# A change to a kernel

A Trainium2 kernel in raw Bass. Each change is traced through the code before it is run; then its result is given, and at the end why.

## The inputs

The reference program's inputs, by name, type and shape:

~~~text
x: float32 [2, 2048, 512]
cond_8: float32 [2, 8]
L0_cond_weight: float32 [8, 512, 512]
L0_cond_mask: float32 [512, 512]
L0_cond_bias: float32 [512]
L0_ffn_w_gate: float32 [2048, 512]
L0_ffn_w_up: float32 [2048, 512]
L0_ffn_w_down: float32 [512, 2048]
~~~

## The kernel

This version passes the check below. Parts that the changes do not touch are left out, as marked.

~~~python
from contextlib import ExitStack
import concourse.bass as bass
from concourse import mybir
F32 = mybir.dt.float32
BF16 = mybir.dt.bfloat16
F16 = mybir.dt.float16
ALU = mybir.AluOpType
ACT = mybir.ActivationFunctionType
AX = mybir.AxisListType
P = 128
BATCH, SEQ, HID, INNER, G = 2, 2048, 512, 2048, 8
TILES = BATCH * SEQ // P
HALF = TILES // BATCH
KH = HID // P
CH = INNER // 512
KI = INNER // P
PIECES = 4
T16 = P // G
BLOCKS = P // T16
EARLY = 6
FIRST = 3
XSLOTS = 8
COND_BANKS = 8
LATE = TILES - 2
AHEAD = 12
HSLOTS = 3
QSLOTS = 4
SUM_TILE = (8, 14, 21)
SUM_BANK = (10 % 8, 16 % 8, 23 % 8)
ROUND = 12582912.0
QMAX = 127.0
FLOOR = 1e-5
GATE, UP, MIX = 0, 2, 6
A, B, LAST = 4, 5, (6, 7)
LATE_SLICES = {(0, 1): (0, 0), (0, 3): (0, 1), (1, 0): (0, 2), (1, 1): (0, 3), (1, 3): (1, 0), (2, 0): (1, 1),
               (2, 1): (1, 2), (2, 2): (1, 3)}
PAIRS = HALF - 1
NB = HID // 2
KB = KI // 2
QBUF = 4
LOOP = range(2, 7)
def build(nc, xT, x, y_col, wcond, mask, bias, w_gate, w_up, w_down, out):
    with ExitStack() as ctx:
        def sb(name, shape, dt):
            return ctx.enter_context(nc.sbuf_tensor(name, shape, dt))
        def sem(name):
            return ctx.enter_context(nc.semaphore(name))
        tern_gate = sb("tern_gate", [P, CH, KH, 512], BF16)
        tern_up = sb("tern_up", [P, CH, KH, 512], BF16)
        tern_down = sb("tern_down", [P, KI, HID], F16)
        mask_sb = tern_down[:, :, :].rearrange("p a n -> p (a n)").bitcast(F32).rearrange("p (b k n) -> p b k n", b=BATCH, k=KH)
        w_bot = sb("w_bot", [P, BATCH, KH, HID], F32)
        qT = sb("qT", [P, TILES, KH, P], BF16)
        xT_sb = sb("xT_sb", [P, XSLOTS, KH, P], F32)
        wc = sb("wc", [P, KH, BLOCKS, HID], F32)
        raw_a = wc[:, 0:2].rearrange("p k g n -> p (k g n)").rearrange("p (a n) -> p a n", a=PIECES)
# ... lines 57 to 61 left out
        prod = area[:, 0:4096].rearrange("p (b n) -> p b n", b=2)
        qsum = area[:, 4096:6144].bitcast(F16).rearrange("p (i k n) -> p i k n", i=4, k=KB)
        q2 = area[:, 6144:7168].bitcast(F16)
        silu = area[:, 7168:8192].rearrange("p (b n) -> p b n", b=2)
        post = w_bot[:, :].rearrange("p b k n -> p (b k n)")
        shared = post[:, 0:NB]
        result = sb("result", [P, 2, HID], F32)
        x_res = sb("x_res", [P, 2, HID], F32)
        h_sb = sb("h_sb", [P, HSLOTS, HID], F32)
        q_sb = sb("q_sb", [P, QSLOTS, HID], BF16)
        bias_sb = sb("bias_sb", [P, HID], F32)
        y_sb = sb("y_sb", [P, BATCH], F32)
        fold = sb("fold", [P, T16], F32)
# ... lines 75 to 84 left out
        gate_unit = sb("gate_unit", [P, TILES], F32)
# ... lines 86 to 95 left out
        ps = ctx.enter_context(nc.psum_tensor("ps", [P, 8, 512], F32))
# ... lines 97 to 102 left out
        s_qT = [sem(f"s_qT{i}") for i in range(QSLOTS)]
# ... lines 104 to 122 left out
        tern_done = sem("tern_done")
        cond_psum = sem("cond_psum")
        h_ready = sem("h_ready")
# ... lines 126 to 129 left out
        gate_psum = sem("gate_psum")
        up_psum = sem("up_psum")
        silu_ready = sem("silu_ready")
        prod_ready = sem("prod_ready")
        part_ready = sem("part_ready")
        p_col = sem("p_col")
        p_rounded = sem("p_rounded")
        combo_ready = sem("combo_ready")
        sum_ready = sem("sum_ready")
        shared_copied = sem("shared_copied")
        seed_copied = sem("seed_copied")
        c11_out = sem("c11_out")
        c12_out = sem("c12_out")
# ... lines 143 to 153 left out
        last_ready = sem("last_ready")
        last_rounded = sem("last_rounded")
        raws = [raw_a, raw_b, raw_a]
        abs_out = [tern_gate[:, :].rearrange("p c k n -> p c (k n)"), tern_up[:, :].rearrange("p c k n -> p c (k n)"),
                   tern_down[:, :].rearrange("p (a k) n -> p a (k n)", a=PIECES).bitcast(BF16)]
        terns = [tern_gate[:, :].rearrange("p c k n -> p c (k n)"), tern_up[:, :].rearrange("p c k n -> p c (k n)"),
                 tern_down[:, :].rearrange("p (a k) n -> p a (k n)", a=PIECES)]
        block = ctx.enter_context(nc.Block())
        @block.sync
        def _(sp):
            def load_xT(t):
                if t >= XSLOTS:
                    sp.wait_ge(cond_psum, t - XSLOTS + 1)
                sp.dma_start(xT_sb[:, t % XSLOTS], xT[t]).then_inc(s_xT[t % XSLOTS], 16)
            def load_mask(b, k):
                sp.dma_start(mask_sb[:, b, k], mask[b, :, k]).then_inc(s_mask[b][k], 16)
# ... lines 170 to 173 left out
            def load_raw(m, src, a):
                sp.dma_start(raws[m][:, a], src[a]).then_inc(s_raw[m][a], 16)
# ... lines 176 to 243 left out
            for i in range(2):
                sp.wait_ge(last_ready, i + 1)
                sp.dma_start(out[LATE + i], h_sb[:, i]).then_inc(s_last, 16)
            for par in range(2):
                sp.wait_ge(s_store[par], 16 * PAIRS)
            sp.wait_ge(s_last, 32)
        @block.gpsimd
        def _(pool):
            nc.gpsimd.memset(ident[:, :], 0.0).then_inc(ident_zero, 1)
            pool.wait_ge(ident_zero, 1)
            nc.gpsimd.affine_select(out=ident[:, :], in_=ident[:, :], compare_op=ALU.not_equal, fill=1.0, base=0,
                                    pattern=[[-1, P]], channel_multiplier=1).then_inc(ident_ready, 1)
            nc.gpsimd.memset(ones[:, :], 1.0).then_inc(ones_ready, 1)
            for m in range(3):
                pool.wait_ge(mean_step, 3 * (m + 1))
                for a in range(PIECES):
                    nc.gpsimd.tensor_scalar(raws[m][:, a], raws[m][:, a], w_inv[:, m:m + 1], ROUND, ALU.mult, ALU.add
                                            ).then_inc(scaled, 1)
            b11, b12 = tern_down[:, 0:KB, 0:NB], tern_down[:, 0:KB, NB:HID]
            b21, b22 = tern_down[:, KB:KI, 0:NB], tern_down[:, KB:KI, NB:HID]
            pool.wait_ge(tern_done, 3 * PIECES)
            nc.gpsimd.tensor_tensor(combo[:, 0], b12, b11, ALU.subtract).then_inc(combo_ready, 1)
            nc.gpsimd.tensor_tensor(combo[:, 2], b22, b12, ALU.subtract).then_inc(combo_ready, 1)
            pool.wait_ge(combo_ready, 1)
            nc.gpsimd.tensor_tensor(combo[:, 1], b22, combo[:, 0], ALU.subtract).then_inc(combo_ready, 1)
            pool.wait_ge(combo_ready, 3)
            nc.gpsimd.tensor_tensor(combo[:, 3], b21, combo[:, 1], ALU.subtract).then_inc(combo_ready, 1)
            def unit_of(t):
                pool.wait_ge(p_col, 3 * t + 1)
                nc.gpsimd.tensor_scalar(out_unit[:, t:t + 1], p_max[:, t % 2:t % 2 + 1], up_step[:, t:t + 1], w_mean[:, 2:3],
                                        ALU.mult, ALU.mult).then_inc(unit_done, 1)
            def finish_first(j):
                pool.wait_ge(c11_out, j + 1)
                pool.wait_ge(c12_out, j + 1)
                pool.wait_ge(s_xres[0], 16 * j + 16)
                nc.gpsimd.tensor_tensor(result[:, 0], result[:, 0], x_res[:, 0], ALU.add).then_inc(result_ready, 1)
            def scale_c22(j):
                pool.wait_ge(c22_done, j + 1)
                nc.gpsimd.tensor_scalar(result[:, 1, NB:HID], result[:, 1, NB:HID], out_unit[:, 2 * j + 1:2 * j + 2], 1.0,
                                        ALU.mult, ALU.mult).then_inc(c22_scaled, 1)
            def finish_second(j):
                pool.wait_ge(c21_out, j + 1)
                pool.wait_ge(c22_scaled, j + 1)
                pool.wait_ge(s_xres[1], 16 * j + 16)
                nc.gpsimd.tensor_tensor(result[:, 1], result[:, 1], x_res[:, 1], ALU.add).then_inc(result_ready, 1)
            for t in range(TILES):
                if t >= 5 and t % 2 == 1:
                    finish_second((t - 5) // 2)
                elif t >= 4 and t % 2 == 0:
                    finish_first((t - 4) // 2)
                    scale_c22((t - 4) // 2)
                unit_of(t)
            finish_first(PAIRS - 1)
            scale_c22(PAIRS - 1)
            finish_second(PAIRS - 1)
        @block.scalar
        def _(act):
            def abs_sum_piece(m, a):
                act.wait_ge(s_raw[m][a], 16)
                if m == 2 and a == 0:
                    act.wait_ge(w_bot0_ready, KH)
                    act.wait_ge(w_bot1_ready, KH)
                nc.scalar.activation(abs_out[m][:, a], raws[m][:, a], ACT.Abs, accum_out=abs_sum[:, m, a:a + 1]
                                     ).then_inc(abs_done, 1)
            def cond_round(t):
                slot, q = t % HSLOTS, t % QSLOTS
                act.wait_ge(h_col, 3 * t + 3)
                nc.scalar.activation(h_sb[:, slot], h_sb[:, slot], ACT.Copy, bias=ROUND, scale=h_inv[:, slot:slot + 1]
                                     ).then_inc(h_rounded, 1)
                act.wait_ge(h_rounded, t + 1)
                if t >= QSLOTS:
                    act.wait_ge(s_qT[q], 16 * (t // QSLOTS))
                nc.scalar.activation(q_sb[:, q], h_sb[:, slot], ACT.Copy, bias=-ROUND).then_inc(q_ready, 1)
            def silu_chunk(s, c):
                act.wait_ge(gate_psum, 4 * s + c + 1)
                if isinstance(s, int) and s == 0 and c == 0:
                    act.wait_ge(units_ready, 4)
                if isinstance(s, int) and s == HALF and c == 0:
                    act.wait_ge(units_ready, 8)
                if not (isinstance(s, int) and s == 0 and c < 2):
                    act.wait_ge(prod_ready, 4 * s + c - 1)
                unit = gate_unit[:, s:s + 1] if isinstance(s, int) else gate_unit[:, bass.ds(s, 1)]
                nc.scalar.activation(silu[:, c % 2], ps[:, GATE + c % 2], ACT.Silu, scale=unit).then_inc(silu_ready, 1)
            def round_tile(t, par):
                act.wait_ge(p_col, 3 * t + 3)
                nc.scalar.activation(prod[:, par], prod[:, par], ACT.Copy, bias=ROUND, scale=p_scale[:, par:par + 1]
                                     ).then_inc(p_rounded, 1)
            def convert(t, par, half):
                if t < TILES - 1:
                    act.wait_ge(p_rounded, t + 1)
                else:
                    act.wait_ge(last_rounded, half + 1)
                if t > 0:
                    act.wait_ge(s_q2T[half], 16 * t)
                nc.scalar.activation(q2[:, 1024 * half:1024 * half + 1024], prod[:, par, 1024 * half:1024 * half + 1024],
                                     ACT.Copy, bias=-ROUND).then_inc(q2_ready, 1)
            def copy_shared(j):
                act.wait_ge(down_psum, 7 * j + 1)
                if j > 0:
                    act.wait_ge(c22_done, j)
                nc.scalar.activation(shared, ps[:, A, 0:NB], ACT.Copy).then_inc(shared_copied, 1)
            def copy_seed(j):
                act.wait_ge(down_psum, 7 * j + 2)
                if j > 0:
                    act.wait_ge(c12_out, j)
                nc.scalar.activation(ps[:, B, 0:NB], ps[:, A, 0:NB], ACT.Copy).then_inc(seed_copied, 1)
            def scale_c11(j):
                act.wait_ge(down_psum, 7 * j + 3)
                act.wait_ge(unit_done, 2 * j + 1)
                if j > 0:
                    act.wait_ge(s_store[0], 16 * j)
                nc.scalar.activation(result[:, 0, 0:NB], ps[:, B, 0:NB], ACT.Copy, scale=out_unit[:, 2 * j:2 * j + 1]
                                     ).then_inc(c11_out, 1)
            def scale_c12(j):
                act.wait_ge(down_psum, 7 * j + 5)
                nc.scalar.activation(result[:, 0, NB:HID], ps[:, B, 0:NB], ACT.Copy, scale=out_unit[:, 2 * j:2 * j + 1]
                                     ).then_inc(c12_out, 1)
            def scale_c21(j):
                act.wait_ge(down_psum, 7 * j + 7)
                act.wait_ge(unit_done, 2 * j + 2)
                if j > 0:
                    act.wait_ge(s_store[1], 16 * j)
                nc.scalar.activation(result[:, 1, 0:NB], ps[:, A, 0:NB], ACT.Copy, scale=out_unit[:, 2 * j + 1:2 * j + 2]
                                     ).then_inc(c21_out, 1)
            def odd_step(s):
                j = (s - 3) // 2 if s >= 3 else None
                if s >= 5:
                    scale_c21(j - 1)
                silu_chunk(s, 0)
                silu_chunk(s, 1)
                round_tile(s - 1, 0)
                if j is not None:
                    copy_shared(j)
                silu_chunk(s, 2)
                convert(s - 1, 0, 0)
                if j is not None:
                    copy_seed(j)
                silu_chunk(s, 3)
                convert(s - 1, 0, 1)
                if s == 3:
                    cond_round(LATE + 1)
            def even_step(s):
                j = (s - 4) // 2 if s >= 4 else None
                if j is not None:
                    scale_c11(j)
                silu_chunk(s, 0)
                silu_chunk(s, 1)
                if s > 0:
                    round_tile(s - 1, 1)
                if j is not None:
                    scale_c12(j)
                silu_chunk(s, 2)
                if s > 0:
                    for half in range(2):
                        convert(s - 1, 1, half)
                silu_chunk(s, 3)
                if s == 2:
                    cond_round(LATE)
            for i in range(4):
                nc.scalar.dma_start(wc[:, 0, 2 * i:2 * i + 2], wcond[0, :, 2 * i:2 * i + 2]).then_inc(s_wc[0][i], 16)
            act.wait_ge(s_small, 16)
            nc.scalar.activation(warm[:, :], y_sb[:, 0:1], ACT.Silu)
            act.wait_ge(half_ready, 1)
            for k in range(KH):
                act.wait_ge(mix_psum, 2 * k + 1)
                for b in range(BATCH):
                    nc.scalar.activation(w_bot[:, b, k], ps[:, MIX], ACT.Copy, scale=half_on[:, b:b + 1]
# ... lines 411 to 419 left out
                even_step(s)
                odd_step(s + 1)
            scale_c11(PAIRS - 1)
            convert(TILES - 1, 1, 0)
            scale_c12(PAIRS - 1)
            convert(TILES - 1, 1, 1)
            scale_c21(PAIRS - 1)
        @block.vector
        def _(dve):
            def mix_weights():
# ... lines 430 to 432 left out
                nc.vector.tensor_reduce(half_on[:, :], ident[:, :].rearrange("p (c h m) -> p h c m", h=2, m=T16), AX.XY,
                                        ALU.add).then_inc(half_ready, 1)
                dve.wait_ge(s_small, 16)
                dve.wait_ge(fold_ready, 1)
# ... lines 437 to 493 left out
            def column(tensor, s):
                return tensor[:, s:s + 1] if isinstance(s, int) else tensor[:, bass.ds(s, 1)]
            def add_blocks(j, i, b0, b1):
                first = isinstance(j, int) and j == 0
                a11, a12 = q2T[:, b0, 0:KB], q2T[:, b0, KB:KI]
                a21, a22 = q2T[:, b1, 0:KB], q2T[:, b1, KB:KI]
                if i == 0:
                    for half in range(2):
                        dve.wait_ge(s_q2T[half], 32 * j + 32)
                if not first:
                    dve.wait_ge(down_psum, 7 * j - (6, 3, 1, 2)[i])
                if i in (1, 3):
                    dve.wait_ge(sum_ready, 4 * j + (0, 1, 0, 2)[i])
                in0, in1, op = ((a21, a22, ALU.add), (qsum[:, 0], a11, ALU.subtract), (a11, a21, ALU.subtract),
                                (a12, qsum[:, 1], ALU.subtract))[i]
                nc.vector.tensor_tensor(qsum[:, i], in0, in1, op).then_inc(sum_ready, 1)
            def sum_seed(j):
                dve.wait_ge(down_psum, 7 * j + 4)
                dve.wait_ge(shared_copied, j + 1)
                dve.wait_ge(c11_out, j + 1)
                nc.vector.tensor_tensor(ps[:, B, 0:NB], ps[:, A, 0:NB], shared, ALU.add).then_inc(seed_summed, 1)
            def sum_c22(j):
                first = isinstance(j, int) and j == 0
                dve.wait_ge(down_psum, 7 * j + 6)
                if not first:
                    dve.wait_ge(s_store[1], 16 * j)
                nc.vector.tensor_tensor(result[:, 1, NB:HID], ps[:, A, 0:NB], shared, ALU.add).then_inc(c22_done, 1)
            def finish_last(i):
                dve.wait_ge(plain_psum, 1 + i)
                dve.wait_ge(s_xtail, 32)
                dve.wait_ge(unit_done, TILES)
                nc.vector.scalar_tensor_tensor(out=h_sb[:, i], in0=ps[:, LAST[i]], scalar=column(out_unit, LATE + i),
                                               in1=x_tail[:, i], op0=ALU.mult, op1=ALU.add).then_inc(last_ready, 1)
            def product(s, par, c):
                dve.wait_ge(silu_ready, 4 * s + c + 1)
                dve.wait_ge(up_psum, 4 * s + c + 1)
                if c == 0 and not (isinstance(s, int) and s < 2):
                    dve.wait_ge(q2_ready, 2 * s - 2)
                nc.vector.tensor_tensor(prod[:, par, 512 * c:512 * c + 512], ps[:, UP + c % 2], silu[:, c % 2], ALU.mult
                                        ).then_inc(prod_ready, 1)
            def largest(s, par, i, lo, hi):
                dve.wait_ge(prod_ready, 4 * s + hi)
                nc.vector.tensor_reduce(p_part[:, par, i:i + 1], prod[:, par, 512 * lo:512 * hi], AX.X, ALU.max,
                                        apply_absolute_value=True).then_inc(part_ready, 1)
            def step(s, par, late=None, j=None, b0=0):
                b1 = b0 + 1
                if j is not None and par == 1:
                    add_blocks(j, 0, b0, b1)
                product(s, par, 0)
                if j is not None and par == 0:
                    sum_seed(j)
                    add_blocks(j, 3, b0, b1)
                product(s, par, 1)
                if late is not None:
                    cond_tile(late)
                if j is not None and par == 1:
                    add_blocks(j, 1, b0, b1)
                if j is not None and par == 0:
                    add_blocks(j, 2, b0, b1)
                product(s, par, 2)
                if j is not None and par == 0:
                    sum_c22(j)
                largest(s, par, 0, 0, 3)
                product(s, par, 3)
                largest(s, par, 1, 3, 4)
                if not (isinstance(s, int) and s < 2):
                    dve.wait_ge(unit_done, s - 1)
                dve.wait_ge(part_ready, 2 * s + 2)
                nc.vector.tensor_scalar(p_max[:, par:par + 1], p_part[:, par, 0:1], p_part[:, par, 1:2], column(p_floor, s),
                                        ALU.max, ALU.max).then_inc(p_col, 1)
                dve.wait_ge(p_col, 3 * s + 1)
                nc.vector.reciprocal(p_inv[:, par:par + 1], p_max[:, par:par + 1]).then_inc(p_col, 1)
                dve.wait_ge(p_col, 3 * s + 2)
                nc.vector.tensor_scalar(p_scale[:, par:par + 1], p_inv[:, par:par + 1], QMAX, None, ALU.mult
                                        ).then_inc(p_col, 1)
            def round_last():
                dve.wait_ge(p_col, 3 * TILES)
                for half in range(2):
                    cut = prod[:, 1, 1024 * half:1024 * half + 1024]
                    nc.vector.tensor_scalar(cut, cut, p_scale[:, 1:2], ROUND, ALU.mult, ALU.add).then_inc(last_rounded, 1)
# ... lines 574 to 594 left out
            units(1)
            dve.wait_ge(units_ready, 8)
            for s in range(4, 4 * LOOP[0]):
                step(s, s % 2, j=(s - 4 + s % 2) // 2, b0=(s - 4 + s % 2) % QBUF)
            with dve.Fori(LOOP[0], LOOP[-1] + 1, 1) as u:
                step(4 * u, 0, j=2 * u - 2, b0=0)
                step(4 * u + 1, 1, j=2 * u - 1, b0=2)
                step(4 * u + 2, 0, j=2 * u - 1, b0=2)
                step(4 * u + 3, 1, j=2 * u, b0=0)
            for s in range(4 * LOOP[-1] + 4, TILES):
                step(s, s % 2, j=(s - 4 + s % 2) // 2, b0=(s - 4 + s % 2) % QBUF)
            round_last()
            sum_seed(PAIRS - 1)
            add_blocks(PAIRS - 1, 3, (LATE - 2) % QBUF, (LATE - 1) % QBUF)
# ... lines 609 to 613 left out
        def _(pe):
            def cond_products(t, ks):
                for k in ks:
                    ins = nc.tensor.matmul(ps[:, t % COND_BANKS], xT_sb[:, t % XSLOTS, k], w_bot[:, t // HALF, k],
                                           start=(k == 0), stop=(k == KH - 1))
                    if k == KH - 1:
                        ins.then_inc(cond_psum, 1)
            def mix_products(k):
# ... lines 622 to 624 left out
                for half in range(2):
                    for c in range(4):
                        if half == 0:
                            pe.wait_ge(s_wc[k][c], 16)
                        ins = nc.tensor.matmul(ps[32 * c:32 * c + 32, MIX + half], mix_w[:, T16 * half:T16 * half + 32],
                                               wc[:, k, 2 * c + half], start=True, stop=True)
                    ins.then_inc(mix_psum, 1)
            def early_products(k, tiles):
                pe.wait_ge(w_bot0_ready, k + 1)
                for t in tiles:
                    if k == 0:
                        pe.wait_ge(s_xT[t], 16)
                    cond_products(t, [k])
            def chunk(s, c, slot=None):
                if not (isinstance(s, int) and s == 0 and c < 2):
                    pe.wait_ge(silu_ready, 4 * s + c - 1)
                    pe.wait_ge(prod_ready, 4 * s + c - 1)
                for w, bank, done in ((tern_gate, GATE, gate_psum), (tern_up, UP, up_psum)):
                    for k in range(KH):
                        tile = qT[:, s, k] if slot is None else qT[:, bass.ds(slot, 1), k].rearrange("p a n -> p (a n)")
                        ins = nc.tensor.matmul(ps[:, bank + c % 2], tile, w[:, c, k], start=(k == 0), stop=(k == KH - 1))
                    ins.then_inc(done, 1)
            def down_product(j, i, b0, b1):
                first = isinstance(j, int) and j == 0
                if i == 0 and not first:
                    pe.wait_ge(c21_out, j)
                if i == 1:
                    pe.wait_ge(shared_copied, j + 1)
                if i == 2:
                    pe.wait_ge(seed_copied, j + 1)
                if i == 4:
                    pe.wait_ge(seed_summed, j + 1)
                if i == 6:
                    pe.wait_ge(c22_done, j + 1)
                if i in (1, 2):
                    pe.wait_ge(s_q2T[i - 1], 32 * j + 16)
                if i == 6:
                    pe.wait_ge(s_q2T[1], 32 * j + 32)
                if i in (0, 3, 4, 5):
                    pe.wait_ge(sum_ready, 4 * j + (1, 0, 0, 2, 3, 4)[i])
                bank = (A, A, B, A, B, A, A)[i]
                for k in range(KB):
                    tile, weight = ((qsum[:, 0, k], combo[:, 0, k]), (q2T[:, b0, k], tern_down[:, k, 0:NB]),
                                    (q2T[:, b0, KB + k], tern_down[:, KB + k, 0:NB]), (qsum[:, 1, k], combo[:, 1, k]),
                                    (qsum[:, 3, k], tern_down[:, KB + k, NB:HID]), (qsum[:, 2, k], combo[:, 2, k]),
                                    (q2T[:, b1, KB + k], combo[:, 3, k]))[i]
                    ins = nc.tensor.matmul(ps[:, bank, 0:NB], tile, weight, start=(i < 2 and k == 0), stop=(k == KB - 1),
                                           skip_group_check=(i >= 2))
                ins.then_inc(down_psum, 1)
            def down_plain(t, half):
                pe.wait_ge(s_q2T[half], 16 * t + 16)
                for k in range(KB * half, KB * half + KB):
                    ins = nc.tensor.matmul(ps[:, LAST[t - LATE]], q2T[:, t % QBUF, k], tern_down[:, k], start=(k == 0),
                                           stop=(k == KI - 1))
                if half == 1:
                    ins.then_inc(plain_psum, 1)
# ... lines 681 to 711 left out
            for s in range(3):
# ... lines 713 to 717 left out
                for c in range(CH):
                    if s == 0:
                        pe.wait_ge(tern_done, PIECES + c + 1)
                        if c < 2:
                            pe.wait_ge(h_ready, LATE - 3 + c)
                    chunk(s, c)
                    if (s, c) in LATE_SLICES:
# ... lines 725 to 727 left out
                            pe.wait_ge(s_xT[t % XSLOTS], 16 * (t // XSLOTS + 1))
                        cond_products(t, [k])
            pe.wait_ge(h_ready, LATE)
            def step(s, odd, j, b0, slot=None):
                for c in range(CH):
                    chunk(s, c, slot)
                    if not odd:
                        down_product(j, c + 3, b0, b0 + 1)
                    elif c > 0:
                        down_product(j, c - 1, b0, b0 + 1)
            pe.wait_ge(combo_ready, 4)
            step(3, 1, 0, 0)
            for s in range(4, 4 * LOOP[0]):
                step(s, s % 2, (s - 4 + s % 2) // 2, (s - 4 + s % 2) % QBUF)
            with pe.Fori(LOOP[0], LOOP[-1] + 1, 1) as u:
                step(4 * u, 0, 2 * u - 2, 0, 4 * u)
                step(4 * u + 1, 1, 2 * u - 1, 2, 4 * u + 1)
                step(4 * u + 2, 0, 2 * u - 1, 2, 4 * u + 2)
                step(4 * u + 3, 1, 2 * u, 0, 4 * u + 3)
            for q in range(QSLOTS):
                pe.wait_ge(s_qT[q], 16 * (TILES // QSLOTS))
            for s in range(4 * LOOP[-1] + 4, TILES):
                step(s, s % 2, (s - 4 + s % 2) // 2, (s - 4 + s % 2) % QBUF)
            b0 = (LATE - 2) % QBUF
            down_product(PAIRS - 1, 3, b0, b0 + 1)
            for half in range(2):
                down_plain(LATE, half)
            down_product(PAIRS - 1, 4, b0, b0 + 1)
            down_product(PAIRS - 1, 5, b0, b0 + 1)
            down_plain(LATE + 1, 0)
            down_product(PAIRS - 1, 6, b0, b0 + 1)
            down_plain(LATE + 1, 1)
def kernel(x, cond_8, L0_cond_weight, L0_cond_mask, L0_cond_bias, L0_ffn_w_gate, L0_ffn_w_up, L0_ffn_w_down):
# ... lines 761 to 763 left out
    def a(v):
        return np.ascontiguousarray(v)
# ... lines 766 to 783 left out
    aps = {n: nc.dram_tensor(n, v.shape, mybir.dt.from_np(v.dtype), kind="ExternalInput").ap() for n, v in arrays.items()}
    out = nc.dram_tensor("out", (TILES, P, HID), F32, kind="ExternalOutput").ap()
# ... lines 786 to 789 left out
~~~

## The check

Each version is built for the chip and then run in the instruction-level simulator with its race detector on. The run must end, and the outputs must be finite and agree with the reference within bounds. A version can fail by a data race, a semaphore race, a deadlock, NaN or inf, wrong values, a read of memory that it has not written, or a refusal by the build. The simulator fills memory that was never written with NaN and refuses most reads of bytes that still belong to an earlier tile. The race detector takes semaphore waits and drains, with what follows from them, as order. Queue order serves between TensorE's matmuls and transposes, except in the row-tile case below; on another engine it does not order a compute instruction's write after an earlier compute instruction's read, whatever the distance. It also counts as data races, when nothing orders them, two engines on one PSUM bank and 32-partition quadrant, reads included; two matmuls from different row tiles of one tiling mode into one bank and quadrant; and two Pool instructions in which different Q7 cores both read or both write the same 16 partitions, the cores being counted from each operand's start partition. A wait on an engine's compute instruction covers its earlier compute instructions. Most reads of SBUF or PSUM bytes last written under another tensor's name are refused, padding included.

## Change 1, to the kernel above

~~~diff
--- before.py
+++ after.py
@@ -31,7 +31,11 @@
 QMAX = 127.0
 FLOOR = 1e-5
 GATE, UP, MIX = 0, 2, 6
-A, B, LAST = 4, 5, (6, 7)
+A, B, GA, GB, LAST = 4, 5, 6, 7, (6, 7)
+GFIRST = 2
+GROUPS = HALF - GFIRST
+GSTEP = 2 * GFIRST
+ORDER = (0, 2, 1, 3)
 LATE_SLICES = {(0, 1): (0, 0), (0, 3): (0, 1), (1, 0): (0, 2), (1, 1): (0, 3), (1, 3): (1, 0), (2, 0): (1, 1),
                (2, 1): (1, 2), (2, 2): (1, 3)}
 PAIRS = HALF - 1
@@ -45,12 +49,12 @@
             return ctx.enter_context(nc.sbuf_tensor(name, shape, dt))
         def sem(name):
             return ctx.enter_context(nc.semaphore(name))
-        tern_gate = sb("tern_gate", [P, CH, KH, 512], BF16)
-        tern_up = sb("tern_up", [P, CH, KH, 512], BF16)
+        tern_gate = sb("tern_gate", [P, CH, KH, 512], F16)
+        tern_up = sb("tern_up", [P, CH, KH, 512], F16)
         tern_down = sb("tern_down", [P, KI, HID], F16)
         mask_sb = tern_down[:, :, :].rearrange("p a n -> p (a n)").bitcast(F32).rearrange("p (b k n) -> p b k n", b=BATCH, k=KH)
         w_bot = sb("w_bot", [P, BATCH, KH, HID], F32)
-        qT = sb("qT", [P, TILES, KH, P], BF16)
+        qT = sb("qT", [P, TILES, KH, P], F16)
         xT_sb = sb("xT_sb", [P, XSLOTS, KH, P], F32)
         wc = sb("wc", [P, KH, BLOCKS, HID], F32)
         raw_a = wc[:, 0:2].rearrange("p k g n -> p (k g n)").rearrange("p (a n) -> p a n", a=PIECES)
@@ -65,10 +69,15 @@
         silu = area[:, 7168:8192].rearrange("p (b n) -> p b n", b=2)
         post = w_bot[:, :].rearrange("p b k n -> p (b k n)")
         shared = post[:, 0:NB]
+        gshared = post[:, 512:1024]
+        gc22 = post[:, 1024:1536]
+        gsilu = post[:, 1536:2560].rearrange("p (b n) -> p b n", b=2)
+        gsum = post[:, 2560:3584].bitcast(F16).rearrange("p (b i k n) -> p b i k n", b=2, i=4, k=2)
+        gcombo = sb("gcombo", [P, 4, 2, 512], F16)
         result = sb("result", [P, 2, HID], F32)
         x_res = sb("x_res", [P, 2, HID], F32)
         h_sb = sb("h_sb", [P, HSLOTS, HID], F32)
-        q_sb = sb("q_sb", [P, QSLOTS, HID], BF16)
+        q_sb = sb("q_sb", [P, QSLOTS, HID], F16)
         bias_sb = sb("bias_sb", [P, HID], F32)
         y_sb = sb("y_sb", [P, BATCH], F32)
         fold = sb("fold", [P, T16], F32)
@@ -136,6 +145,14 @@
         p_rounded = sem("p_rounded")
         combo_ready = sem("combo_ready")
         sum_ready = sem("sum_ready")
+        gcombo_ready = sem("gcombo_ready")
+        gsum_ready = sem("gsum_ready")
+        group_psum = sem("group_psum")
+        gshared_copied = sem("gshared_copied")
+        gseed_copied = sem("gseed_copied")
+        gseed_summed = sem("gseed_summed")
+        gc22_done = sem("gc22_done")
+        gsilu_ready = sem("gsilu_ready")
         shared_copied = sem("shared_copied")
         seed_copied = sem("seed_copied")
         c11_out = sem("c11_out")
@@ -154,7 +171,8 @@
         last_ready = sem("last_ready")
         last_rounded = sem("last_rounded")
         raws = [raw_a, raw_b, raw_a]
-        abs_out = [tern_gate[:, :].rearrange("p c k n -> p c (k n)"), tern_up[:, :].rearrange("p c k n -> p c (k n)"),
+        abs_out = [tern_gate[:, :].rearrange("p c k n -> p c (k n)").bitcast(BF16),
+                   tern_up[:, :].rearrange("p c k n -> p c (k n)").bitcast(BF16),
                    tern_down[:, :].rearrange("p (a k) n -> p a (k n)", a=PIECES).bitcast(BF16)]
         terns = [tern_gate[:, :].rearrange("p c k n -> p c (k n)"), tern_up[:, :].rearrange("p c k n -> p c (k n)"),
                  tern_down[:, :].rearrange("p (a k) n -> p a (k n)", a=PIECES)]
@@ -254,11 +272,23 @@
             nc.gpsimd.affine_select(out=ident[:, :], in_=ident[:, :], compare_op=ALU.not_equal, fill=1.0, base=0,
                                     pattern=[[-1, P]], channel_multiplier=1).then_inc(ident_ready, 1)
             nc.gpsimd.memset(ones[:, :], 1.0).then_inc(ones_ready, 1)
+            def combine_gate():
+                b11, b12 = tern_gate[:, 2, 0:2], tern_gate[:, 3, 0:2]
+                b21, b22 = tern_gate[:, 2, 2:4], tern_gate[:, 3, 2:4]
+                pool.wait_ge(tern_done, PIECES)
+                nc.gpsimd.tensor_tensor(gcombo[:, 0], b12, b11, ALU.subtract).then_inc(gcombo_ready, 1)
+                nc.gpsimd.tensor_tensor(gcombo[:, 2], b22, b12, ALU.subtract).then_inc(gcombo_ready, 1)
+                pool.wait_ge(gcombo_ready, 1)
+                nc.gpsimd.tensor_tensor(gcombo[:, 1], b22, gcombo[:, 0], ALU.subtract).then_inc(gcombo_ready, 1)
+                pool.wait_ge(gcombo_ready, 3)
+                nc.gpsimd.tensor_tensor(gcombo[:, 3], b21, gcombo[:, 1], ALU.subtract).then_inc(gcombo_ready, 1)
             for m in range(3):
                 pool.wait_ge(mean_step, 3 * (m + 1))
                 for a in range(PIECES):
                     nc.gpsimd.tensor_scalar(raws[m][:, a], raws[m][:, a], w_inv[:, m:m + 1], ROUND, ALU.mult, ALU.add
                                             ).then_inc(scaled, 1)
+                if m == 1:
+                    combine_gate()
             b11, b12 = tern_down[:, 0:KB, 0:NB], tern_down[:, 0:KB, NB:HID]
             b21, b22 = tern_down[:, KB:KI, 0:NB], tern_down[:, KB:KI, NB:HID]
             pool.wait_ge(tern_done, 3 * PIECES)
@@ -286,12 +316,39 @@
                 pool.wait_ge(c22_scaled, j + 1)
                 pool.wait_ge(s_xres[1], 16 * j + 16)
                 nc.gpsimd.tensor_tensor(result[:, 1], result[:, 1], x_res[:, 1], ALU.add).then_inc(result_ready, 1)
+            def add_tiles(g, i):
+                t0, t1, b = GSTEP + 2 * g, GSTEP + 2 * g + 1, g % 2
+                a11, a12, a21, a22 = qT[:, t0, 0:2], qT[:, t0, 2:4], qT[:, t1, 0:2], qT[:, t1, 2:4]
+                if i == 0:
+                    if g == 0:
+                        pool.wait_ge(cond_psum, TILES)
+                        for q in range(QSLOTS):
+                            pool.wait_ge(s_qT[q], 16 * ((LATE - 1 - q) // QSLOTS + 1))
+                    if g == GROUPS - 1:
+                        for q in range(QSLOTS):
+                            pool.wait_ge(s_qT[q], 16 * (TILES // QSLOTS))
+                    if g >= 2:
+                        pool.wait_ge(group_psum, 7 * g - 7)
+                if i in (1, 3):
+                    pool.wait_ge(gsum_ready, 4 * g + (0, 1, 0, 2)[i])
+                in0, in1, op = ((a21, a22, ALU.add), (gsum[:, b, 0], a11, ALU.subtract), (a11, a21, ALU.subtract),
+                                (a12, gsum[:, b, 1], ALU.subtract))[i]
+                nc.gpsimd.tensor_tensor(gsum[:, b, i], in0, in1, op).then_inc(gsum_ready, 1)
             for t in range(TILES):
-                if t >= 5 and t % 2 == 1:
-                    finish_second((t - 5) // 2)
-                elif t >= 4 and t % 2 == 0:
-                    finish_first((t - 4) // 2)
-                    scale_c22((t - 4) // 2)
+                if t % 2 == 0:
+                    if GSTEP - 2 <= t < TILES - 2:
+                        add_tiles((t - GSTEP + 2) // 2, 0)
+                        add_tiles((t - GSTEP + 2) // 2, 1)
+                    if t >= 4:
+                        finish_first((t - 4) // 2)
+                else:
+                    if t >= 5:
+                        scale_c22((t - 5) // 2)
+                    if GSTEP - 1 <= t < TILES - 2:
+                        add_tiles((t - GSTEP + 1) // 2, 3)
+                        add_tiles((t - GSTEP + 1) // 2, 2)
+                    if t >= 5:
+                        finish_second((t - 5) // 2)
                 unit_of(t)
             finish_first(PAIRS - 1)
             scale_c22(PAIRS - 1)
@@ -314,16 +371,38 @@
                 if t >= QSLOTS:
                     act.wait_ge(s_qT[q], 16 * (t // QSLOTS))
                 nc.scalar.activation(q_sb[:, q], h_sb[:, slot], ACT.Copy, bias=-ROUND).then_inc(q_ready, 1)
-            def silu_chunk(s, c):
-                act.wait_ge(gate_psum, 4 * s + c + 1)
-                if isinstance(s, int) and s == 0 and c == 0:
+            def unit_column(s):
+                return gate_unit[:, s:s + 1]
+            def silu_chunk(s, i):
+                n = 4 * s + i if s < GSTEP else 2 * (s + GSTEP) + i // 2
+                act.wait_ge(gate_psum, n + 1)
+                if s == 0 and i == 0:
                     act.wait_ge(units_ready, 4)
-                if isinstance(s, int) and s == HALF and c == 0:
+                if s == HALF and i == 0:
                     act.wait_ge(units_ready, 8)
-                if not (isinstance(s, int) and s == 0 and c < 2):
-                    act.wait_ge(prod_ready, 4 * s + c - 1)
-                unit = gate_unit[:, s:s + 1] if isinstance(s, int) else gate_unit[:, bass.ds(s, 1)]
-                nc.scalar.activation(silu[:, c % 2], ps[:, GATE + c % 2], ACT.Silu, scale=unit).then_inc(silu_ready, 1)
+                if n >= 2:
+                    act.wait_ge(prod_ready, 4 * s + i - 1 if s < GSTEP else 4 * s + i - 3)
+                nc.scalar.activation(silu[:, n % 2], ps[:, GATE + n % 2], ACT.Silu, scale=unit_column(s)).then_inc(silu_ready, 1)
+            def copy_gshared(g):
+                act.wait_ge(group_psum, 7 * g + 1)
+                if g > 0:
+                    act.wait_ge(gc22_done, g)
+                nc.scalar.activation(gshared, ps[:, GA], ACT.Copy).then_inc(gshared_copied, 1)
+            def copy_gseed(g):
+                act.wait_ge(group_psum, 7 * g + 2)
+                if g == 0:
+                    act.wait_ge(h_ready, TILES)
+                nc.scalar.activation(ps[:, GB], ps[:, GA], ACT.Copy).then_inc(gseed_copied, 1)
+            def silu_block(g, i):
+                s = GSTEP + 2 * g
+                if i < 3:
+                    act.wait_ge(group_psum, 7 * g + (3, 6, 7)[i])
+                else:
+                    act.wait_ge(gc22_done, g + 1)
+                if g > 0 or i >= 2:
+                    act.wait_ge(prod_ready, 4 * s + (-2, 0, 2, 4)[i])
+                source = (ps[:, GB], ps[:, GB], ps[:, GA], gc22)[i]
+                nc.scalar.activation(gsilu[:, i % 2], source, ACT.Silu, scale=unit_column(s + i // 2)).then_inc(gsilu_ready, 1)
             def round_tile(t, par):
                 act.wait_ge(p_col, 3 * t + 3)
                 nc.scalar.activation(prod[:, par], prod[:, par], ACT.Copy, bias=ROUND, scale=p_scale[:, par:par + 1]
@@ -367,36 +446,58 @@
                                      ).then_inc(c21_out, 1)
             def odd_step(s):
                 j = (s - 3) // 2 if s >= 3 else None
+                g = (s - GSTEP) // 2 if s >= GSTEP else None
+                nxt = (s + 1 - GSTEP) // 2 if GSTEP - 1 <= s < TILES - 1 else None
+                if g is not None:
+                    silu_block(g, 2)
+                silu_chunk(s, 0)
+                if g is not None:
+                    silu_block(g, 3)
+                else:
+                    silu_chunk(s, 1)
+                round_tile(s - 1, 0)
                 if s >= 5:
                     scale_c21(j - 1)
-                silu_chunk(s, 0)
-                silu_chunk(s, 1)
-                round_tile(s - 1, 0)
-                if j is not None:
-                    copy_shared(j)
+                if nxt is not None:
+                    copy_gshared(nxt)
                 silu_chunk(s, 2)
                 convert(s - 1, 0, 0)
                 if j is not None:
+                    copy_shared(j)
+                if nxt is not None:
+                    copy_gseed(nxt)
+                if g is None:
+                    silu_chunk(s, 3)
+                convert(s - 1, 0, 1)
+                if j is not None:
                     copy_seed(j)
-                silu_chunk(s, 3)
-                convert(s - 1, 0, 1)
                 if s == 3:
                     cond_round(LATE + 1)
             def even_step(s):
                 j = (s - 4) // 2 if s >= 4 else None
-                if j is not None:
-                    scale_c11(j)
+                g = (s - GSTEP) // 2 if s >= GSTEP else None
+                if g is not None:
+                    silu_block(g, 0)
                 silu_chunk(s, 0)
-                silu_chunk(s, 1)
+                if g is None:
+                    silu_chunk(s, 1)
                 if s > 0:
                     round_tile(s - 1, 1)
                 if j is not None:
+                    scale_c11(j)
+                if s > 0 and g is not None:
+                    convert(s - 1, 1, 0)
+                if g is not None:
+                    silu_block(g, 1)
+                silu_chunk(s, 2)
+                if s > 0 and g is None:
+                    convert(s - 1, 1, 0)
+                if s > 0:
+                    convert(s - 1, 1, 1)
+                if j is not None:
                     scale_c12(j)
-                silu_chunk(s, 2)
-                if s > 0:
-                    for half in range(2):
-                        convert(s - 1, 1, half)
-                silu_chunk(s, 3)
+                if g is None:
+                    silu_chunk(s, 3)
                 if s == 2:
                     cond_round(LATE)
             for i in range(4):
@@ -420,9 +521,9 @@
                 even_step(s)
                 odd_step(s + 1)
             scale_c11(PAIRS - 1)
-            convert(TILES - 1, 1, 0)
+            for half in range(2):
+                convert(TILES - 1, 1, half)
             scale_c12(PAIRS - 1)
-            convert(TILES - 1, 1, 1)
             scale_c21(PAIRS - 1)
         @block.vector
         def _(dve):
@@ -524,37 +625,61 @@
                 dve.wait_ge(unit_done, TILES)
                 nc.vector.scalar_tensor_tensor(out=h_sb[:, i], in0=ps[:, LAST[i]], scalar=column(out_unit, LATE + i),
                                                in1=x_tail[:, i], op0=ALU.mult, op1=ALU.add).then_inc(last_ready, 1)
-            def product(s, par, c):
-                dve.wait_ge(silu_ready, 4 * s + c + 1)
-                dve.wait_ge(up_psum, 4 * s + c + 1)
-                if c == 0 and not (isinstance(s, int) and s < 2):
+            def product(s, par, i, g=None):
+                c = i if g is None else ORDER[i]
+                if g is None:
+                    dve.wait_ge(silu_ready, 4 * s + i + 1)
+                    source = silu[:, i % 2]
+                elif i % 2 == 0:
+                    dve.wait_ge(silu_ready, 2 * (s + GSTEP) + i // 2 + 1)
+                    source = silu[:, i // 2]
+                else:
+                    dve.wait_ge(gsilu_ready, 4 * g + 2 * par + i // 2 + 1)
+                    source = gsilu[:, i // 2]
+                dve.wait_ge(up_psum, 4 * s + i + 1)
+                if i == 0 and not (isinstance(s, int) and s < 2):
                     dve.wait_ge(q2_ready, 2 * s - 2)
-                nc.vector.tensor_tensor(prod[:, par, 512 * c:512 * c + 512], ps[:, UP + c % 2], silu[:, c % 2], ALU.mult
+                nc.vector.tensor_tensor(prod[:, par, 512 * c:512 * c + 512], ps[:, UP + i % 2], source, ALU.mult
                                         ).then_inc(prod_ready, 1)
+            def sum_gseed(g):
+                dve.wait_ge(group_psum, 7 * g + 4)
+                dve.wait_ge(gshared_copied, g + 1)
+                dve.wait_ge(gsilu_ready, 4 * g + 1)
+                nc.vector.tensor_tensor(ps[:, GB], ps[:, GA], gshared, ALU.add).then_inc(gseed_summed, 1)
+            def sum_gc22(g):
+                first = isinstance(g, int) and g == 0
+                dve.wait_ge(group_psum, 7 * g + 5)
+                if not first:
+                    dve.wait_ge(gsilu_ready, 4 * g)
+                nc.vector.tensor_tensor(gc22, ps[:, GA], gshared, ALU.add).then_inc(gc22_done, 1)
             def largest(s, par, i, lo, hi):
                 dve.wait_ge(prod_ready, 4 * s + hi)
                 nc.vector.tensor_reduce(p_part[:, par, i:i + 1], prod[:, par, 512 * lo:512 * hi], AX.X, ALU.max,
                                         apply_absolute_value=True).then_inc(part_ready, 1)
-            def step(s, par, late=None, j=None, b0=0):
+            def step(s, par, late=None, j=None, b0=0, g=None):
                 b1 = b0 + 1
+                product(s, par, 0, g)
+                if g is not None and par == 0:
+                    sum_gseed(g)
                 if j is not None and par == 1:
                     add_blocks(j, 0, b0, b1)
-                product(s, par, 0)
-                if j is not None and par == 0:
-                    sum_seed(j)
-                    add_blocks(j, 3, b0, b1)
-                product(s, par, 1)
+                product(s, par, 1, g)
                 if late is not None:
                     cond_tile(late)
                 if j is not None and par == 1:
                     add_blocks(j, 1, b0, b1)
                 if j is not None and par == 0:
+                    sum_seed(j)
+                    add_blocks(j, 3, b0, b1)
+                if g is not None and par == 0:
+                    sum_gc22(g)
+                if j is not None and par == 0:
                     add_blocks(j, 2, b0, b1)
-                product(s, par, 2)
+                product(s, par, 2, g)
+                largest(s, par, 0, 0, 3)
+                product(s, par, 3, g)
                 if j is not None and par == 0:
                     sum_c22(j)
-                largest(s, par, 0, 0, 3)
-                product(s, par, 3)
                 largest(s, par, 1, 3, 4)
                 if not (isinstance(s, int) and s < 2):
                     dve.wait_ge(unit_done, s - 1)
@@ -595,14 +720,14 @@
             units(1)
             dve.wait_ge(units_ready, 8)
             for s in range(4, 4 * LOOP[0]):
-                step(s, s % 2, j=(s - 4 + s % 2) // 2, b0=(s - 4 + s % 2) % QBUF)
+                step(s, s % 2, j=(s - 4 + s % 2) // 2, b0=(s - 4 + s % 2) % QBUF, g=(s - GSTEP) // 2)
             with dve.Fori(LOOP[0], LOOP[-1] + 1, 1) as u:
-                step(4 * u, 0, j=2 * u - 2, b0=0)
-                step(4 * u + 1, 1, j=2 * u - 1, b0=2)
-                step(4 * u + 2, 0, j=2 * u - 1, b0=2)
-                step(4 * u + 3, 1, j=2 * u, b0=0)
+                step(4 * u, 0, j=2 * u - 2, b0=0, g=2 * u - GFIRST)
+                step(4 * u + 1, 1, j=2 * u - 1, b0=2, g=2 * u - GFIRST)
+                step(4 * u + 2, 0, j=2 * u - 1, b0=2, g=2 * u + 1 - GFIRST)
+                step(4 * u + 3, 1, j=2 * u, b0=0, g=2 * u + 1 - GFIRST)
             for s in range(4 * LOOP[-1] + 4, TILES):
-                step(s, s % 2, j=(s - 4 + s % 2) // 2, b0=(s - 4 + s % 2) % QBUF)
+                step(s, s % 2, j=(s - 4 + s % 2) // 2, b0=(s - 4 + s % 2) % QBUF, g=(s - GSTEP) // 2)
             round_last()
             sum_seed(PAIRS - 1)
             add_blocks(PAIRS - 1, 3, (LATE - 2) % QBUF, (LATE - 1) % QBUF)
@@ -635,15 +760,52 @@
                     if k == 0:
                         pe.wait_ge(s_xT[t], 16)
                     cond_products(t, [k])
-            def chunk(s, c, slot=None):
-                if not (isinstance(s, int) and s == 0 and c < 2):
-                    pe.wait_ge(silu_ready, 4 * s + c - 1)
-                    pe.wait_ge(prod_ready, 4 * s + c - 1)
-                for w, bank, done in ((tern_gate, GATE, gate_psum), (tern_up, UP, up_psum)):
+            def tile_of(t, k):
+                return qT[:, t, k] if isinstance(t, int) else qT[:, bass.ds(t, 1), k].rearrange("p a n -> p (a n)")
+            def chunk(s, i, grouped=False):
+                c = ORDER[i] if grouped else i
+                if not grouped or i % 2 == 0:
+                    n = 2 * (s + GSTEP) + i // 2 if grouped else 4 * s + i
+                    if not (isinstance(s, int) and s == 0 and i < 2):
+                        pe.wait_ge(silu_ready, n - 1)
+                    bank = GATE + (i // 2 if grouped else i % 2)
                     for k in range(KH):
-                        tile = qT[:, s, k] if slot is None else qT[:, bass.ds(slot, 1), k].rearrange("p a n -> p (a n)")
-                        ins = nc.tensor.matmul(ps[:, bank + c % 2], tile, w[:, c, k], start=(k == 0), stop=(k == KH - 1))
-                    ins.then_inc(done, 1)
+                        ins = nc.tensor.matmul(ps[:, bank], tile_of(s, k), tern_gate[:, c, k], start=(k == 0), stop=(k == KH - 1))
+                    ins.then_inc(gate_psum, 1)
+                if not (isinstance(s, int) and s == 0 and i < 2):
+                    pe.wait_ge(prod_ready, 4 * s + i - 1)
+                for k in range(KH):
+                    ins = nc.tensor.matmul(ps[:, UP + i % 2], tile_of(s, k), tern_up[:, c, k], start=(k == 0), stop=(k == KH - 1))
+                ins.then_inc(up_psum, 1)
+            def group_product(g, i, t0, b):
+                first = isinstance(g, int) and g == 0
+                if i == 0:
+                    if first:
+                        pe.wait_ge(gcombo_ready, 4)
+                        pe.wait_ge(h_ready, LATE + 1)
+                    else:
+                        pe.wait_ge(gsilu_ready, 4 * g - 1)
+                if i == 1:
+                    pe.wait_ge(gshared_copied, g + 1)
+                if i == 2:
+                    pe.wait_ge(gseed_copied, g + 1)
+                if i == 4:
+                    pe.wait_ge(gseed_summed, g + 1)
+                if i == 6:
+                    pe.wait_ge(gc22_done, g + 1)
+                if i in (0, 3, 4, 5):
+                    pe.wait_ge(gsum_ready, 4 * g + (1, 0, 0, 2, 4, 3)[i])
+                bank = (GA, GA, GB, GA, GA, GB, GA)[i]
+                for k in range(2):
+                    if i in (1, 2, 6):
+                        tile = tile_of(t0 + (1 if i == 6 else 0), k + (0 if i == 1 else 2))
+                    else:
+                        tile = gsum[:, b, {0: 0, 3: 1, 4: 2, 5: 3}[i], k]
+                    weight = (gcombo[:, 0, k], tern_gate[:, 2, k], tern_gate[:, 2, 2 + k], gcombo[:, 1, k], gcombo[:, 2, k],
+                              tern_gate[:, 3, 2 + k], gcombo[:, 3, k])[i]
+                    ins = nc.tensor.matmul(ps[:, bank], tile, weight, start=(i < 2 and k == 0), stop=(k == 1),
+                                           skip_group_check=(i >= 2))
+                ins.then_inc(group_psum, 1)
             def down_product(j, i, b0, b1):
                 first = isinstance(j, int) and j == 0
                 if i == 0 and not first:
@@ -728,30 +890,39 @@
                             pe.wait_ge(s_xT[t % XSLOTS], 16 * (t // XSLOTS + 1))
                         cond_products(t, [k])
             pe.wait_ge(h_ready, LATE)
-            def step(s, odd, j, b0, slot=None):
-                for c in range(CH):
-                    chunk(s, c, slot)
-                    if not odd:
-                        down_product(j, c + 3, b0, b0 + 1)
-                    elif c > 0:
-                        down_product(j, c - 1, b0, b0 + 1)
+            def step(s, odd, j, b0, g, gb, grouped=True):
+                for i in range(CH):
+                    chunk(s, i, grouped)
+                    if odd:
+                        if i == 0 and not (isinstance(j, int) and j == 0):
+                            down_product(j - 1, 6, (b0 + 2) % QBUF, (b0 + 3) % QBUF)
+                        if i >= 2:
+                            down_product(j, i - 2, b0, b0 + 1)
+                        if i >= 1 and g is not None:
+                            group_product(g + 1, i - 1, s + 1, 1 - gb)
+                    else:
+                        down_product(j, i + 2, b0, b0 + 1)
+                        for q in ((3,), (4, 5), (), (6,))[i]:
+                            group_product(g, q, s, gb)
             pe.wait_ge(combo_ready, 4)
-            step(3, 1, 0, 0)
+            step(3, 1, 0, 0, -1, 1, False)
             for s in range(4, 4 * LOOP[0]):
-                step(s, s % 2, (s - 4 + s % 2) // 2, (s - 4 + s % 2) % QBUF)
+                step(s, s % 2, (s - 4 + s % 2) // 2, (s - 4 + s % 2) % QBUF, (s - GSTEP) // 2, (s - GSTEP) // 2 % 2)
             with pe.Fori(LOOP[0], LOOP[-1] + 1, 1) as u:
-                step(4 * u, 0, 2 * u - 2, 0, 4 * u)
-                step(4 * u + 1, 1, 2 * u - 1, 2, 4 * u + 1)
-                step(4 * u + 2, 0, 2 * u - 1, 2, 4 * u + 2)
-                step(4 * u + 3, 1, 2 * u, 0, 4 * u + 3)
+                step(4 * u, 0, 2 * u - 2, 0, 2 * u - GFIRST, GFIRST % 2)
+                step(4 * u + 1, 1, 2 * u - 1, 2, 2 * u - GFIRST, GFIRST % 2)
+                step(4 * u + 2, 0, 2 * u - 1, 2, 2 * u + 1 - GFIRST, 1 - GFIRST % 2)
+                step(4 * u + 3, 1, 2 * u, 0, 2 * u + 1 - GFIRST, 1 - GFIRST % 2)
             for q in range(QSLOTS):
                 pe.wait_ge(s_qT[q], 16 * (TILES // QSLOTS))
             for s in range(4 * LOOP[-1] + 4, TILES):
-                step(s, s % 2, (s - 4 + s % 2) // 2, (s - 4 + s % 2) % QBUF)
+                g = (s - GSTEP) // 2
+                step(s, s % 2, (s - 4 + s % 2) // 2, (s - 4 + s % 2) % QBUF, g if s < TILES - 1 else None, g % 2)
             b0 = (LATE - 2) % QBUF
+            down_product(PAIRS - 1, 2, b0, b0 + 1)
+            down_plain(LATE, 0)
             down_product(PAIRS - 1, 3, b0, b0 + 1)
-            for half in range(2):
-                down_plain(LATE, half)
+            down_plain(LATE, 1)
             down_product(PAIRS - 1, 4, b0, b0 + 1)
             down_product(PAIRS - 1, 5, b0, b0 + 1)
             down_plain(LATE + 1, 0)
~~~

### Trace

1. Hunks in order.
   - Constants: GA=6, GB=7, GFIRST=2, GROUPS=14, GSTEP=4, ORDER.
   - `tern_gate`, `tern_up`, `qT` and `q_sb` become F16. New views of `w_bot`: `gshared`, `gc22`, `gsilu`, `gsum`. New tensor `gcombo`, 8192 bytes.
   - Eight new semaphores; BF16 bitcasts in `abs_out`.
   - Pool: `combine_gate`, `add_tiles`, and moved finish/scale calls.
   - ACT: `silu_chunk` renumbered, `copy_gshared`, `copy_gseed` and `silu_block` added, steps reordered.
   - DVE: `product` with ORDER, `sum_gseed`, `sum_gc22`, step reordered, calls given `g`.
   - PE: `chunk(grouped)`, `group_product`, down products shifted one place, new tail.

2. Views in `w_bot` (4096 floats per partition). `shared` is 0:256, `gshared` 512:1024, `gc22` 1024:1536, `gsilu` 1536:2560, `gsum` 2560:3584. They are disjoint. `gsum` holds 2048 F16 = 2·4·2·128, which fits. The condition matmuls read `w_bot`. Pool's first write follows `pool.wait_ge(cond_psum, TILES)`. ACT's `gshared` write follows `group_psum` 1, which PE issues after its last condition matmul. The total space cannot be formed, since the lines declaring several tensors are left out.

3. Pool's sums. The order is i=0, 1, 3, 2, giving `gsum_ready` 4g+1, +2, +3, +4. PE waits `(1, 0, 0, 2, 4, 3)[i]`: product 0 (sum 0) at +1, product 3 (sum 1) at +2, product 4 (sum 2) at +4, product 5 (sum 3) at +3. All match. Reuse of b=g%2 waits `group_psum` 7g-7. For g=2 that is 7, all of group 0. For g=13 it is 84, groups 0 to 11.
   The `s_qT` waits for g=0 are 128, 128, 112, 112, which are exactly tiles 0 to 29. Could tile 30's transpose meet the 112? `cond_round(30)` itself waits `s_qT[2]` at 112 before it writes `q_sb`, so no. Group 13 waits for all tiles.

4. PSUM banks 6 and 7. Tile 30 used bank 6 and tile 31 bank 7. PE waits `h_ready` 31 before GA, and ACT waits `h_ready` 32 before its first GB write. At the end, `down_plain(30, 0)` overwrites bank 6. PE has by then waited `prod_ready` 126 in `chunk(31, 3)`. Product (31,1) needs `gsilu_ready` 55, which is `silu_block(13, 2)`, the last reader of GA outside DVE. That closes.

5. Progress in step 3. On PE, i=1 gives group product 0, i=2 gives down 0 and group 1, i=3 gives down 1 and group 2. On ACT: silu 0, silu 1, round, `copy_gshared(0)`, silu 2, convert, `copy_shared(0)`, `copy_gseed(0)`, silu 3. Group 1 needs `gshared_copied`, already given. `copy_gseed` needs `group_psum` 2, given at i=2. No cycle shows. `copy_gseed(0)` also needs `h_ready` 32 from `cond_tile`, whose body is left out.

6. Down products shift. Even steps run products 2 to 5 of j; the next odd step runs product 6. At s=9 (u=2), b0=2 gives (0,1) for j-1, matching the even step's b0=0. `scale_c12` waits 7j+5 (product 4, i=2 of the even step), and `scale_c21` waits 7j+7 in the next odd step. Consistent. The guard on `q2T` reuse is in `transpose_q2`, left out.

7. PE gate and up banks. Ungrouped n=4s+i; grouped n=2(s+4)+i//2. At s=4, i=0, n=16 follows n=15 of step 3. The gate bank's previous user is n-2, and `silu_ready` n-1 covers it. The up bank waits `prod_ready` 4s+i-1, covering the product two earlier. Products go to columns 0, 2, 1, 3, so `largest(…, 0, 3)` has columns 0 to 2 written by then.

8. ACT reuse of `silu[:, n % 2]`. The new wait is `act.wait_ge(prod_ready, 4 * s + i - 1 if s < GSTEP else 4 * s + i - 3)`. Middle trip s=10, i=0: n=28, slot 0. Its last reader is product (9,0), number 36, so 37 is needed and 40-3=37 is waited. For s=10, i=2: slot 1, product (9,2), needed 39, waited 39. Both hold.
   The first grouped trip s=4, i=0 has n=16, slot 0. The previous slot-0 chunk is n=14, which is s=3, i=2 of an ungrouped step. Its reader is `product(3, 1, 2)` with `source = silu[:, i % 2]`, number 14, so `prod_ready` 15 is needed. The wait is 16-3 = 13. It is two short.

9. Does another path supply 15?
   - ACT: `silu_chunk(3, 3)` waits 14. `copy_shared` and `copy_seed` wait `down_psum` 1 and 2. `silu_block(0, 0)` waits `group_psum` 3 and skips `prod_ready`, because `g > 0 or i >= 2` is false. `round_tile(3, 1)`, which waits `p_col` 12, comes only after `silu_chunk(4, 0)`.
   - PE before `gate_psum` 17: `chunk(3, 3)` waits `prod_ready` 14. `chunk(4, 0)` waits `silu_ready` 15, then runs its gate matmuls and increments `gate_psum` before `pe.wait_ge(prod_ready, 4 * s + i - 1)` = 15.
   - Down product 0 waits `sum_ready` 1, from `add_blocks(0, 0)`, between DVE products (3,0) and (3,1). Group products 0 to 2 wait `gsum_ready` 1 and ACT copies.
   - `h_ready` 32: printed `step` calls `cond_tile(late)` before `product(s, par, 2, g)`. ACT also needs `h_ready` 32 before silu (3,3), so placing that signal after DVE step 3 would stop the kernel. `cond_round(31)` waits on `h_col`. The `cond_tile` body and its callers are left out, but within `step` they support at most 14.
   - Pool's signals seen by then come from t=2 or earlier.
   No printed path carries the completion of product (3,2).

10. Effect: ACT's write of `silu[:, 0]` for tile 4 is unordered with DVE's read of it for tile 3, chunk 2. ACT and DVE are independent processors, which the Trainium skill's architecture overview says synchronise only through semaphores. The old wait at this place was 4·4+0-1 = 15, which covered it.

11. Neighbour s=4, i=2: slot 1, n=17, previous n=15, reader product (3,3), needed 16, waited 15. Here `round_tile(3, 1)` has already waited `p_col` 12, which covers all products of step 3. This one closes, so only i=0 stays open.

12. Group buffers on ACT and DVE. `silu_block(g, 0)` waits `prod_ready` 4s-2: for g=1, s=6, that is 22, and the last reader of `gsilu[:, 0]` is product (5,1), number 21. Exact. i=1 waits 24 for product (5,3), i=2 waits 4s+2 for product (s,1), and i=3 waits 4s+4 for product (s,3). `sum_gc22` waits `gsilu_ready` 4g, after the previous read of `gc22`. `sum_gseed` waits for `silu_block(g, 0)` before it rewrites GB. All close.

13. Weighing. The group algebra's counts, buffer reuse and bank handovers hold. The seam between ungrouped step 3 and grouped step 4 does not: the steady-state offset of 3 is applied where the slot's previous user is a chunk of the four-chunk step. The missing order is structural, so a detector that works from waits should report it whatever the timing. No deadlock or build refusal is visible ahead of it. The forecast is a data race on `silu[:, 0]`.

Verdict before the run: it fails with a data race (chance of passing: 6 in 100).

### Result

The version failed with a data race.

~~~text
RaceCondition: Single-core race (core 0)
WRITE(wc) without proper synchronization with prior op READ(wc) which is DVE instruction #218, but this WRITE is only synchronized with DVE instructions through #216.
Prior Instruction I-2473 : DVE TensorTensor wait:S[up_psum]>=15 out=[dt.float32@wc_set+11264:[[16384, 128], [1, 512]]] in=[dt.float32@ps_set+1024:[[4096, 128], [1, 512]], dt.float32@wc_set+15360:[[16384, 128], [1, 512]]] op=AluOpType.mult  update:S[prod_ready]++1
Current Instruction I-1114 : ACT Activation wait:S[prod_ready]>=13 out=[dt.float32@wc_set+15360:[[16384, 128], [1, 512]]] in=[dt.float32@ps_set:[[4096, 128], [1, 512]], 0, dt.float32@gate_unit_set+4:[[32, 128], [1, 1]], 0] func=ActivationFunctionType.Silu  update:S[silu_ready]++1
~~~

## Trying a fix

Step 8 found it: the ACT Silu waiting for prod_ready 13 is silu_chunk(4, 0), and DVE #218 (I-2473, up_psum 15) is product(3, 1, 2), the fifteenth, which reads the same bytes at wc_set+15360. The repair must wait for 15; s = 4 needs the ungrouped offset.

~~~diff
--- before.py
+++ after.py
@@ -382,5 +382,5 @@
                     act.wait_ge(units_ready, 8)
                 if n >= 2:
-                    act.wait_ge(prod_ready, 4 * s + i - 1 if s < GSTEP else 4 * s + i - 3)
+                    act.wait_ge(prod_ready, 4 * s + i - 1 if s <= GSTEP else 4 * s + i - 3)
                 nc.scalar.activation(silu[:, n % 2], ps[:, GATE + n % 2], ACT.Silu, scale=unit_column(s)).then_inc(silu_ready, 1)
             def copy_gshared(g):
~~~

For s = 4 the waits become 15 at i = 0 and 17 at i = 2, against 15 and 16 needed; later steps keep their exact counts. Product 15 needs nothing from tile 4, and product 17 needs only silu_chunk(4, 0) and its up matmul, so neither wait closes a cycle. No space or increment changes. The remaining risk is a second fault behind the first, likely in left-out transposes or loads; the other printed handovers count out. Chance of passing: 83 in 100.

The patched version passed the check.

The pass confirms the one-line cure; the patched version was not run on a chip. "s = 4 needs the ungrouped offset" holds only at i=0: 17 exceeds the 16 needed at i=2. It adds no order there: `silu_block(0, 1)` already follows `sum_gseed(0)`, hence product (4,0). "needs only silu_chunk(4, 0) and its up matmul" is false: `product(4, 0, 0)` also waits `q2_ready` 6, which ACT's converts of tiles 0 to 2 give before `silu_chunk(4, 0)`. "Product 15 needs nothing from tile 4" is false too: PE runs `group_product(0, 0, 4, 0)` before `chunk(3, 2)`, and its `gsum_ready` 1 comes from `add_tiles(0, 0)`, which waits for tile 4's transpose. That path does not need `silu_chunk(4, 0)`, so still no cycle closes.

## Why change 1 failed

Engines are ordered only through semaphores; the Trainium skill's architecture overview calls unsynchronised access a real hazard. The passing kernel's wait here, 4·4+0-1, covered the read. In the change, `silu_chunk(3, 3)` carried ACT only to 14, and PE raises `gate_psum` 17 before its own wait for 15. On a chip, tile 4's values could replace tile 3's while DVE reads them (not run).

The trace in hindsight. Steps 8 and 9 decided it, and both hold: one found the short count, the other excluded the remaining printed paths. The message agrees, since ACT had DVE only through #216. Steps 5 and 9 touched the left-out `cond_tile`. The patched version's pass settles, for the simulator, the progress doubt over `h_ready` 32 in step 5, the space total left open in step 2 and the `q2T` guard left open in step 6.

To carry over. When a change alters how often later loop steps use a rotating buffer, recompute the reuse wait for every slot whose previous user still follows the old numbering, unless another wait already gives that order.
